# A change to a kernel

A Trainium2 kernel in raw Bass. Each change is traced through the code before it is run; then its result is given, and at the end why.

## The inputs

The reference program's inputs, by name, type and shape:

~~~text
x: float32 [16, 256, 128]
ctx_768: float32 [16, 64, 96]
mask_1x1xSxS2_bk0: bool [1, 1, 256, 64]
g_xattn: float32 [4]
g_ffn: float32 [4]
L0_xattn_Wq: float32 [128, 512]
L0_xattn_Wk: float32 [96, 512]
L0_xattn_Wv: float32 [96, 512]
L0_xattn_Wo: float32 [512, 128]
L0_xattn_bo: float32 [128]
L0_ffn_gate_w: float32 [8, 128]
L0_ffn_down_w: float32 [8, 64, 128]
L0_ffn_down_b: float32 [8, 64]
L0_ffn_up_w: float32 [8, 128, 64]
L0_ffn_up_b: float32 [8, 128]
L1_xattn_wq: float32 [128, 128]
L1_xattn_bq: float32 [128]
L1_xattn_wk: float32 [96, 128]
L1_xattn_bk: float32 [128]
L1_xattn_wv: float32 [96, 128]
L1_xattn_bv: float32 [128]
L1_xattn_wo: float32 [128, 128]
L1_xattn_bo: float32 [128]
L1_ffn_router_w: float32 [128, 8]
L1_ffn_router_b: float32 [8]
L1_ffn_we_gate: float32 [8, 128, 128]
L1_ffn_we_up: float32 [8, 128, 128]
L1_ffn_we_down: float32 [8, 128, 128]
L2_xattn_Wq: float32 [128, 1024]
L2_xattn_Wk: float32 [96, 1024]
L2_xattn_Wv: float32 [96, 1024]
L2_xattn_Wo: float32 [1024, 128]
L2_xattn_bo: float32 [128]
L2_ffn_gate_w: float32 [8, 128]
L2_ffn_gate_bias: float32 [8]
L2_ffn_w1: float32 [8, 128, 128]
L2_ffn_w3: float32 [8, 128, 128]
L2_ffn_w2: float32 [8, 128, 128]
L2_ffn_sw1: float32 [256, 128]
L2_ffn_sw3: float32 [256, 128]
L2_ffn_sw2: float32 [128, 256]
L3_xattn_ln_gamma: float32 [128]
L3_xattn_ln_beta: float32 [128]
L3_xattn_Wq: float32 [128, 1024]
L3_xattn_Wkv: float32 [96, 2048]
L3_xattn_Wo: float32 [1024, 128]
L3_xattn_bo: float32 [128]
L3_ffn_clip_x: float32 [1]
L3_ffn_clip_down: float32 [1]
L3_ffn_w_gate: float32 [352, 128]
L3_ffn_w_up: float32 [352, 128]
L3_ffn_w_down: float32 [128, 352]
~~~

## The kernel

This version passes the check below. Parts that the changes do not touch are left out, as marked.

~~~python
from contextlib import ExitStack
import concourse.bass as bass
from concourse import mybir
F32 = mybir.dt.float32
# ... lines 5 to 10 stand in the diff
ds = bass.ds
P = 128
BATCHES = 16
SEQ = 256
D = 128
KEYS = 64
DC = 96
TILES = BATCHES * SEQ // P
BANK = 512
# ... lines 20 to 26 stand in the diff
BIG = 3e38
class Layer:
    def __init__(self, l, H, dh, K, before):
        self.l, self.H, self.dh, self.K, self.scale = l, H, dh, K, dh ** -0.5
# ... lines 31 to 41 left out
ATTN = []
# ... lines 43 to 48 left out
class Signals:
    def __init__(self, sem):
        self.x_loaded = sem("x_loaded")
        self.small_loaded = sem("small_loaded")
# ... lines 53 to 56 left out
        self.f0_loaded = sem("f0_loaded")
# ... lines 58 to 79 left out
        self.bq_made = sem("bq_made")
# ... lines 81 to 98 left out
        self.out_done = sem("out_done")
# ... lines 100 to 106 left out
        self.xT2_evac = sem("xT2_evac")
        self.ctx_b_done = sem("ctx_b_done")
        self.g_done = sem("g_done")
# ... lines 110 to 139 stand in the diff
        self.w2_evac = sem("w2_evac")
        self.gu_done = sem("gu_done")
# ... lines 142 to 170 left out
def opening(step):
    for t in OPENING:
        step(t, t % 4, t // 4)
def beside(step, t, between):
    step(t, t % 4, t // 4, between)
# ... lines 176 to 189 left out
def done(eng, sem, n):
    if not isinstance(n, int) or n >= 0:
        eng.wait_ge(sem, n + 1)
# ... lines 193 to 198 left out
def flamingo_program(nc, io):
    with ExitStack() as ctx:
        def sb(name, shape, dt=F32):
            return ctx.enter_context(nc.sbuf_tensor(name, shape, dt))
        def ps(name, shape, dt=F32):
            return ctx.enter_context(nc.psum_tensor(name, shape, dt))
        def sem(name):
            return ctx.enter_context(nc.semaphore(name))
        S = [ps("S0", [P, 1024]), ps("S1", [P, 1024])]
        PT = ps("PT", [P, 1024])
        GV = ps("GV", [P, BANK])
        OX = ps("OX", [P, BANK])
# ... lines 211 to 216 left out
        xnT = sb("xnT", [P, TILES * P])
        ctxT = sb("ctxT", [P, BATCHES * KEYS])
        arena = sb("arena", [P, 12288])
        probs = arena[:, 0:4096].rearrange("p (n c) -> p n c", n=4)
        G = arena[:, 4096:8192].rearrange("p (n c) -> p n c", n=4)
# ... lines 222 to 232 left out
        ident = sb("ident", [P, P])
        ident_bf = sb("ident_bf", [P, P], BF16)
        ones = sb("ones", [P, P])
# ... lines 236 to 238 left out
        tg = sb("tg", [P, 8])
# ... lines 240 to 262 left out
        xn2 = sb("xn2", [P, 2, D])
        nmax = sb("nmax", [P, 2, 16])
# ... lines 265 to 286 stand in the diff
        rb = sb("rb", [P, TILES, 8])
        oh1 = sb("oh1", [P, TILES, 8])
        oh2 = sb("oh2", [P, TILES, 8])
        m1 = sb("m1", [P, TILES])
        m2 = sb("m2", [P, TILES])
        r1 = sb("r1", [P, TILES])
        r2 = sb("r2", [P, TILES])
        xn2T = ra[:, :, :].rearrange("p t e -> p (t e)").rearrange("p (n t) -> p n t", n=2)
        gate = sb("gate", [P, TILES, 10])
        moe1 = sb("moe1", [P, 3, 8, P])
# ... lines 297 to 304 stand in the diff
        w_high = sb("w_high", [P, 2 * 10 * P], F32R)
        w_low = sb("w_low", [P, 2 * 10 * P], F32R)
        hid = arena[:, 1024:2048].rearrange("p (a t) -> p a t", a=2)
# ... lines 308 to 337 left out
        def _(sp):
            def load(dst, src, sm):
                sp.dma_start(dst, src).then_inc(sm, 16)
            def attention_weights(a):
# ... lines 342 to 352 left out
                else:
                    sp.dma_start(wk_in[0:DC, 0:w], io[f"L{l}_xattn_{nm[1]}"]).then_inc(s.attn_w_loaded, 16)
                    sp.dma_start(wv_in[0:DC, 0:w], io[f"L{l}_xattn_{nm[2]}"]).then_inc(s.attn_w_loaded, 16)
                sp.dma_start(wo_in[:, 0:w].rearrange("p (c n) -> p c n", n=D),
                             io[f"L{l}_xattn_{nm[3]}"].rearrange("(c p) n -> p c n", p=P)).then_inc(s.attn_w_loaded, 16)
# ... lines 358 to 369 left out
            for l in range(1, 4):
                load(bo_in[:, l, :], io[f"L{l}_xattn_bo"].partition_broadcast(P), s.small_loaded)
            load(ln_g[:, :], io["L3_xattn_ln_gamma"].rearrange("(p a) -> p a", a=1), s.small_loaded)
            load(ln_b[:, :], io["L3_xattn_ln_beta"].rearrange("(p a) -> p a", a=1), s.small_loaded)
# ... lines 374 to 387 stand in the diff
            for n, w in enumerate(("w1", "w3", "w2")):
                load(moe2_in[:, n, 0:8, :], io["L2_ffn_" + w].rearrange("e f d -> f e d"), s.f2_loaded)
            load(moe2_in[:, 0, 8:10, :], io["L2_ffn_sw1"].rearrange("(e f) d -> f e d", f=P), s.f2_loaded)
# ... lines 391 to 401 left out
            for n in range(2):
                sp.wait_ge(stored[n], 16 * (GROUPS // 2))
        W_LOADS = [64, 160, 224, 288]
        @block.gpsimd
        def _(pool):
# ... lines 407 to 417 left out
            pool.affine_select(out=ident[:, :], in_=ident[:, :], compare_op=ALU.not_equal, fill=1.0, base=0,
                               pattern=[[-1, P]], channel_multiplier=1).then_inc(s.consts2, 1)
            pool.affine_select(out=hmask[:, :], in_=hmask[:, :], compare_op=ALU.is_ge, fill=0.0, base=0,
                               pattern=[[-8, 16]], channel_multiplier=1).then_inc(s.consts2, 1)
# ... lines 422 to 425 left out
            def attention(a):
                steps_of_layer = sum(TILES * (1 if b.l != 3 else 6) for b in ATTN[:a.l])
                per = 6 if a.l == 3 else 1
                def step(t, r, i, between=None):
# ... lines 430 to 468 left out
                    if a.l == 1 and r % 2 == 0 and is_batch(b):
                        par = ((r + 4) // 2) % 2
                        done(pool, s.scores_done, a.tile0 + 2 * b - 3)
                        src = kT[:, ds(b * KEYS, KEYS)].unsqueeze(1).to_broadcast([P, 16, KEYS])
# ... lines 473 to 476 left out
            def split(high, low, src, sm, n):
                pool.tensor_copy(high, src).then_inc(sm, 1)
                pool.wait_ge(sm, n + 1)
# ... lines 480 to 486 stand in the diff
                for g in range(2):
                    split_tokens(l, g, slice(g, g + 1))
                with pool.Fori(2, GROUPS) as g:
                    pool.wait_ge(s.gu_done, E * g + (K0 - E))
                    split_tokens(l, g, ds(g % 2, 1))
            pool.wait_ge(s.consts2, 4)
            pool.wait_ge(s.ctxT_evac, 2)
# ... lines 494 to 518 stand in the diff
            opening(step)
            steps(pool, step)
# ... lines 521 to 541 left out
            for g in range(2, GROUPS):
                xg = xnT[:, g * BANK:(g + 1) * BANK]
                done(pool, s.x_scaled, g)
                pool.tensor_scalar(xg, xg, MAGIC + QMAX, MAGIC - QMAX - 1.0, ALU.min, ALU.max).then_inc(s.xq_clamped, 1)
            over_partitions(1)
            def add_y(g, r):
                done(pool, s.y_mul, g)
                pool.tensor_tensor(x[:, ds(4 * g, 4), :], y[:, r, :, :], x[:, ds(4 * g, 4), :], ALU.add).then_inc(s.y_done, 1)
# ... lines 550 to 555 left out
        def _(act):
            for q in range(2):
                act.wait_ge(s.ctxT_done, q + 1)
                act.activation(ctxT[0:DC, BANK * q:BANK * q + BANK], S[0][0:DC, BANK * q:BANK * q + BANK], ACT.Copy).then_inc(s.ctxT_evac, 1)
            def gates():
                act.wait_ge(s.gates_loaded, GATES)
# ... lines 562 to 568 stand in the diff
                    act.wait_ge(s.wt_done, n + 1)
                    act.activation(wT[:, c, 0:P + 2 * K], wT_bank(c)[:, 0:P + 2 * K], ACT.Copy).then_inc(s.wt_evac, 1)
                if between:
                    between()
                if a.small:
# ... lines 574 to 579 stand in the diff
                        if out is M and a.small:
                            continue
                        act.wait_ge(s.m_done if out is M else s.mn_done, (a.md0 if out is M else a.mn0) + q + 1)
                        by_parity = out[0:K, 8 * q:8 * q + 8, :].rearrange("p (c e) d -> p e c d", e=2)
                        for e in range(2):
                            ins = act.activation(by_parity[:, e, :, :], banks[e][0:K, :].rearrange("p (c d) -> p c d", d=D), func, scale=scale)
                        ins.then_inc(sm, 1)
            def attention(a):
                routed, rt0 = a.l in (1, 2), TILES * (a.l - 1)
                def step(t, r, i, between=None):
                    n = t + 1
                    if is_tile(n):
                        done(act, s.sub_done, a.tile0 + n)
                        pr = probs[:, (r + 1) % 4, 0:a.H * KEYS]
                        act.activation(pr, pr, ACT.Exp).then_inc(s.exp_done, 1)
                    n = t + 3
                    if is_tile(n):
# ... lines 597 to 600 left out
                        dst = xT[:, (r + 3) % 2, :]
# ... lines 602 to 606 left out
                    if is_tile(n):
                        done(act, s.xT2_done, a.tile0 + n)
                        dst = xn2T[:, (r + 1) % 2, :] if routed else xnT[:, ds(n * P, P)]
# ... lines 610 to 614 left out
                    def filled(k):
                        if r % 2 == 1:
# ... lines 617 to 621 left out
                            dst = G[:, ds(2 * (pair % 2), 2), 256 * kk:256 * kk + 256]
# ... lines 623 to 635 left out
                    if is_tile(n):
                        for k in range(a.halves):
                            done(act, s.turned, a.half0 + a.halves * n + k)
                            done(act, s.out_done, a.tile0 + n - 2)
                            act.activation(pT[:, r % 2, BANK * k:BANK * k + BANK], PT[:, BANK * k:BANK * k + BANK],
                                           ACT.Copy).then_inc(s.turned_evac, 1)
                    if a.small and is_tile(t + 3):
                        done(act, s.q1_done, t + 3)
                        done(act, s.scores_done, a.tile0 + t + 1)
                        act.activation(qT[:, (r + 3) % 2, :], GV[:, 0:P], ACT.Identity, scale=a.scale, bias=bq_scaled[:, :]).then_inc(s.q1_evac, 1)
# ... lines 646 to 648 left out
                    if routed and is_tile(t - 3):
                        act.wait_ge(s.xT2_evac, a.tile0 + t - 2)
                        act.activation(xnT[:, ds((t - 3) * P, P)], xn2T[:, (r + 1) % 2, :], ACT.Copy).then_inc(s.xnT_copied, 1)
                return step
            prep(ATTN[0], gates)
# ... lines 654 to 687 stand in the diff
                    done(act, s.gu_done, k)
                    done(act, s.hid_done, k - 2)
                    act.activation(silu[:, e % 2, :], S[0][:, BANK * (e % 2):BANK * (e % 2) + BANK], ACT.Silu).then_inc(s.silu_done, 1)
# ... lines 691 to 695 left out
                for e in range(0, E, 2):
                    k = K0 + E * (GROUPS - 1) + e
                    one(k, e)
                    if e in OPENING_EXPERT:
# ... lines 700 to 708 stand in the diff
                act.activation(r2[:, :], r1[:, :], ACT.Exp).then_inc(s.route_exp, 1)
            prep(ATTN[2], second_exp)
            step2 = attention(ATTN[2])
            moe(1, step2)
            steps(act, step2)
            for q in range(8):
                act.wait_ge(s.w2_done, q + 1)
                n = P * min(4, 30 - 4 * q)
                dst = w_high[:, BANK * q:BANK * q + n] if q < 5 else moe2_down[:, 4 * q - 20:min(4 * q - 16, 10), :].rearrange("p e n -> p (e n)")
                act.activation(dst, S[0][:, BANK * (q % 2):BANK * (q % 2) + n], ACT.Copy).then_inc(s.w2_evac, 1)
            act.wait_ge(s.route_step, ROUTE["exp2_ready"])
            act.activation(ra[:, :, :], lg[:, :, :], ACT.Exp).then_inc(s.route_exp, 1)
# ... lines 721 to 724 left out
            for q in range(3):
                act.wait_ge(s.q_done, q + 1)
                act.activation(wq3[:, q, :, :].rearrange("p c n -> p (c n)"), S[q % 2][:, 0:384], ACT.Copy).then_inc(s.q_evac, 1)
# ... lines 728 to 730 left out
            def gate3(g):
                act.activation(xnT[:, ds(g * BANK, BANK)], xnT[:, ds(g * BANK, BANK)], ACT.Identity,
                               scale=sx[:, 1:2], bias=magic[:, :]).then_inc(s.x_scaled, 1)
            def integers_x(g):
# ... lines 735 to 738 left out
                act.activation(xq[:, ds(g, 1), :].rearrange("p a t -> p (a t)"), xnT[:, ds(g * BANK, BANK)], ACT.Identity,
                               bias=neg_magic[:, :]).then_inc(s.xq_made, 1)
            def silu_of(g, c):
                done(act, s.gu3_done, 3 * g + c)
                done(act, s.h3_done, 3 * (g - 1) + c)
                src = S[0][:, BANK * c:BANK * c + BANK] if c < 2 else PT[:, 0:BANK]
# ... lines 745 to 777 left out
        def _(dve):
            dve.memset(ctxT[DC:P, :], 1.0).then_inc(s.ctx_ones, 1)
            def prep(a):
                if a.l:
                    dve.wait_ge(s.add_row_made, 2 * a.l)
                dve.tensor_scalar(add_row[:, :], bo_in[:, a.l, :], tg[:, a.l:a.l + 1], 1.0 / a.H, ALU.mult, ALU.mult).then_inc(s.add_row_made, 1)
                dve.wait_ge(s.add_row_made, 2 * a.l + 1)
                row = N[DC:DC + 1, 0:a.H, :]
                bias = add_row[DC:DC + 1, :].unsqueeze(1).to_broadcast([1, a.H, D])
                if a.small:
                    dve.wait_ge(s.n_evac, a.mn0 + a.H // 8)
                    dve.tensor_tensor(row, row, bias, ALU.add).then_inc(s.add_row_made, 1)
                else:
                    dve.tensor_copy(row, bias).then_inc(s.add_row_made, 1)
            def attention(a):
                H = a.H
# ... lines 794 to 861 left out
            def top2(n, p, L, A, B, one, two, v1, v2, t1):
                bc = lambda v: v.unsqueeze(2).to_broadcast([p, n, 8])
                rv = rev[0:p, :].unsqueeze(1).to_broadcast([p, n, 8])
                route(dve.tensor_reduce(v1, L, AX.X, ALU.max))
                route(dve.tensor_tensor(A, L, bc(v1), ALU.is_equal))
                route(dve.tensor_tensor(A, A, rv, ALU.mult))
                route(dve.tensor_reduce(t1, A, AX.X, ALU.max))
                route(dve.tensor_tensor(one, A, bc(t1), ALU.is_equal))
                route(dve.scalar_tensor_tensor(out=B, in0=one, scalar=-BIG, in1=L, op0=ALU.mult, op1=ALU.add))
                route(dve.tensor_reduce(v2, B, AX.X, ALU.max))
                route(dve.tensor_tensor(A, B, bc(v2), ALU.is_equal))
                route(dve.tensor_tensor(A, A, rv, ALU.mult))
                route(dve.tensor_reduce(t1, A, AX.X, ALU.max))
                route(dve.tensor_tensor(two, A, bc(t1), ALU.is_equal))
            def at(name):
                assert ROUTE[name] == route_count[0], (name, route_count[0])
# ... lines 878 to 883 left out
            dve.wait_ge(s.small_loaded, SMALL)
# ... lines 885 to 891 left out
            steps(dve, step)
# ... lines 893 to 944 stand in the diff
            q = link(dve, s.q_step, [0])
            q(dve.tensor_reduce(q_max[:, 0:6], q_in[:, 0:2, :, :].rearrange("p a c d -> p (a c) d"), AX.X, ALU.max, apply_absolute_value=True))
# ... lines 947 to 950 left out
            q(dve.reciprocal(q_inv[:, 0:7], q_max[:, 0:7]))
            q(dve.tensor_scalar(row_d[:, :], ident[:, :], q_max[:, 6:7], tg[:, 7:8], ALU.mult, ALU.mult))
# ... lines 953 to 967 stand in the diff
            def moe(l, step):
# ... lines 969 to 1084 left out
            def scale_h(g):
                hv = hid3[:, 0:2, g * BANK:(g + 1) * BANK]
                dve.tensor_scalar(hv, hv, sx[:, 3:4], MAGIC, ALU.mult, ALU.add).then_inc(s.h_scaled, 1)
            def clamp_h(g):
                hv = hq[:, g % 2, :, :]
# ... lines 1090 to 1106 left out
        def _(pe):
            def mm(out, lhsT, rhs, start=True, stop=True):
                return pe.matmul(out, lhsT, rhs, start=start, stop=stop)
# ... lines 1110 to 1116 left out
            for n in range(8):
                ins = pe.transpose(S[0][0:DC, P * n:P * n + P], ctx_in[:, n, :], ident[:, :])
# ... lines 1119 to 1125 stand in the diff
                    pe.wait_ge(s.ctxT_evac, 2)
                for c in range(a.wchunks):
                    if c >= 4:
                        pe.wait_ge(s.wt_evac, a.prep0 + c - 3)
                    if c == 2 and a.l == 3:
                        pe.wait_ge(s.w2_evac, 8)
                        pe.wait_ge(s.w2_low, 5)
                    o = wT_bank(c)
                    pe.transpose(o[:, 0:P], wq_in[:, c * P:c * P + P], ident[:, :])
                    pe.transpose(o[:, P:P + K], wk_in[0:K, c * P:c * P + P], ident[0:K, 0:K])
                    pe.transpose(o[:, P + K:P + 2 * K], wv_in[0:K, c * P:c * P + P], ident[0:K, 0:K]).then_inc(s.wt_done, 1)
                pe.wait_ge(s.wt_evac, a.prep0 + min(a.wchunks, 4))
# ... lines 1138 to 1143 stand in the diff
                             for h in range(8 * q, 8 * q + 8)]
                    if q == 1:
                        pe.wait_ge(s.wt_evac, a.prep0 + a.wchunks)
                    if not a.small:
                        for h, cols, rows in heads:
                            ins = mm(m_banks[q][h % 2][0:K, cols], wT[rows, h // 2, P:P + K], wT[rows, h // 2, 0:P])
                        ins.then_inc(s.m_done, 1)
                    for h, cols, rows in heads:
                        if a.small:
                            ins = mm(n_banks[q][h % 2][0:K, cols], kvm[:, h, :], wo_in[:, 0:P])
                        else:
                            c = h // 2
                            ins = mm(n_banks[q][h % 2][0:K, cols], wT[rows, c, P + K:P + 2 * K], wo_in[rows, c * P:c * P + P])
                    ins.then_inc(s.mn_done, 1)
                if a.l == 0:
                    keep_busy(WARM_MN, S[0])
                pe.wait_ge(s.m_evac, a.mn0 + a.H // 8)
                pe.wait_ge(s.n_evac, a.mn0 + a.H // 8)
            def attention(a):
                H, K = a.H, a.K
                routed, rt0 = a.l in (1, 2), TILES * (a.l - 1)
                def step(t, r, i, between=None):
                    n = t + 2
                    if is_tile(n):
                        T, p = a.tile0 + n, r % 2
# ... lines 1169 to 1277 left out
                    if a.small and is_tile(t + 3):
# ... lines 1279 to 1283 left out
                        mm(GV[:, 0:P], wq1, xT[:, (r + 3) % 2, :]).then_inc(s.q1_done, 1)
# ... lines 1285 to 1295 left out
            step = attention(ATTN[0])
            opening(step)
# ... lines 1298 to 1368 stand in the diff
                        done(pe, sm, k - 2)
                        cols = slice(P * (E * n + e), P * (E * n + e) + P)
# ... lines 1371 to 1437 left out
            def gate_up3(g):
                done(pe, s.xq_made, g)
                rhs = xq[:, ds(g, 1), :].rearrange("p a t -> p (a t)")
                for c in range(3):
# ... lines 1442 to 1444 left out
                    mm(S[1][:, BANK * c:BANK * c + BANK] if c < 2 else PT[:, BANK:2 * BANK], wq3[:, 1, c, :], rhs).then_inc(s.gu3_done, 1)
# ... lines 1446 to 1457 left out
            pe.wait_ge(s.h3_done, 3 * GROUPS)
            down3(0, 0)
            down3(1, 1)
            with pe.Fori(1, 4) as i:
# ... lines 1462 to 1479 stand in the diff
def kernel(**inputs):
    import numpy as np
    import concourse.bacc as bacc
# ... lines 1483 to 1490 stand in the diff
    flamingo_program(nc, io)
    got = run_bass_kernel_spmd(nc, [arrays], core_ids=[0])
    return got.results[0]["out"]
~~~

## The check

Each version is built for the chip and then run in the instruction-level simulator with its race detector on. The run must end, and the outputs must be finite and agree with the reference within bounds. A version can fail by a data race, a semaphore race, a deadlock, NaN or inf, wrong values, a read of memory that it has not written, or a refusal by the build. The simulator fills memory that was never written with NaN and refuses most reads of bytes that still belong to an earlier tile. The race detector takes semaphore waits and drains, with what follows from them, as order. Queue order serves between TensorE's matmuls and transposes, except in the row-tile case below; on another engine it does not order a compute instruction's write after an earlier compute instruction's read, whatever the distance. It also counts as data races, when nothing orders them, two engines on one PSUM bank and 32-partition quadrant, reads included; two matmuls from different row tiles of one tiling mode into one bank and quadrant; and two Pool instructions in which different Q7 cores both read or both write the same 16 partitions, the cores being counted from each operand's start partition. A wait on an engine's compute instruction covers its earlier compute instructions. Most reads of SBUF or PSUM bytes last written under another tensor's name are refused, padding included.

## Change 1, to the kernel above

~~~diff
--- before.py
+++ after.py
@@ -5,6 +5,7 @@
 BF16 = mybir.dt.bfloat16
 F32R = mybir.dt.float32r
 U8 = mybir.dt.uint8
+I32 = mybir.dt.int32
 ALU = mybir.AluOpType
 ACT = mybir.ActivationFunctionType
 AX = mybir.AxisListType
@@ -20,7 +21,8 @@
 GROUPS = TILES // 4
 EPS = 1e-5
 EXPERTS = 8
-UP0 = 2 * EXPERTS * P
+BN = 64
+OPENING_BATCH = {12: -5, 13: -4, 14: -3}
 MAGIC = 12582912.0
 QMAX = 127.0
 NEG = -1e30
@@ -110,30 +112,26 @@
         self.g_evac = sem("g_evac")
         self.v_done = sem("v_done")
         self.v_evac = sem("v_evac")
-        self.w0_done = sem("w0_done")
-        self.w0_evac = sem("w0_evac")
-        self.w0_low = sem("w0_low")
         self.f0_logits = sem("f0_logits")
-        self.f0_lg = sem("f0_lg")
         self.f0_exp = sem("f0_exp")
-        self.f0_router_T = sem("f0_router_T")
+        self.f0_picks_T = sem("f0_picks_T")
+        self.f0_gates_T = sem("f0_gates_T")
+        self.f0_idx = sem("f0_idx")
         self.f0_T_evac = sem("f0_T_evac")
         self.f0_cols = sem("f0_cols")
+        self.f0_cols_evac = sem("f0_cols_evac")
+        self.wd_made = sem("wd_made")
+        self.wu_made = sem("wu_made")
         self.up0_done = sem("up0_done")
         self.act0_done = sem("act0_done")
-        self.gated0_done = sem("gated0_done")
         self.down0_done = sem("down0_done")
         self.x0_done = sem("x0_done")
         self.router_done = sem("router_done")
         self.router_evac = sem("router_evac")
         self.xnT_copied = sem("xnT_copied")
-        self.sel_step = sem("sel_step")
         self.w2_low = sem("w2_low")
         self.route_exp = sem("route_exp")
         self.route_step = sem("route_step")
-        self.gwT_done = sem("gwT_done")
-        self.gwT_evac = sem("gwT_evac")
-        self.gates_made = sem("gates_made")
         self.x_split = sem("x_split")
         self.w_split = sem("w_split")
         self.w2_done = sem("w2_done")
@@ -265,22 +263,20 @@
         zsum = sb("zsum", [P, 2, 16])
         zinv = sb("zinv", [P, 2, 16])
         pT = sb("pT", [P, 2, 1024])
-        w0 = sb("w0", [P, 8, P])
-        h0 = arena[:, 0:4096].rearrange("p (a j t) -> p a j t", a=2, j=4)
-        db_in = sb("db_in", [4, P])
+        wd_all = sb("wd_all", [P, EXPERTS * BN])
+        wd_sel = arena[:, 2048:4096].rearrange("p (b c) -> p b c", b=BATCHES)
+        wu_sel = arena[:, 8192:10240].rearrange("p (b d) -> p b d", b=BATCHES)
+        h0 = arena[:, 7168:8192].rearrange("p (a t) -> p a t", a=4)
+        db_in = sb("db_in", [8, BN])
         upb_in = sb("upb_in", [8, D])
-        gw_in = sb("gw_in", [8, 2, D])
-        gw_db = sb("gw_db", [P, 20])
-        gwT = gw_db[:, 0:16].rearrange("p (a e) -> p a e", a=2)
-        db_col = gw_db[:, 16:20]
+        gwT = sb("gwT", [P, 2, 8])
         router_w = sb("router_w", [P, 8])
         router_b = sb("router_b", [P, 8])
         gbias = sb("gbias", [P, 8])
         pooled = sb("pooled", [P, BATCHES])
-        sel_e = pT[0:8, 0, 0:512].rearrange("p (j n) -> p j n", j=4)
-        w0T = sb("w0T", [8, BATCHES])
-        w0col = sb("w0col", [P, 4, BATCHES])
-        w0bias = arena[0:8, 8192:10240].rearrange("p (b d) -> p b d", b=BATCHES)
+        picks0 = sb("picks0", [1, 2, BATCHES], I32)
+        w0T = sb("w0T", [8, 3, BATCHES])
+        w0col = sb("w0col", [P, 2, BATCHES])
         rev = sb("rev", [P, 8])
         lg = sb("lg", [P, TILES, 8])
         ra = sb("ra", [P, TILES, 8])
@@ -297,8 +293,7 @@
         moe2_flat = sb("moe2_flat", [P, 5120])
         moe2_in = moe2_flat[:, 0:3840].rearrange("p (a e n) -> p a e n", a=3, e=10)
         moe2_down = moe2_flat[:, 3840:5120].rearrange("p (e n) -> p e n", e=10)
-        down_in = moe2_flat[:, 3840:4352].rearrange("p (j d) -> p j d", j=4)
-        up_in = moe2_flat[:, 4352:4864].rearrange("p (j n) -> p j n", j=4)
+        wu_all = moe2_flat[:, 3840:4864]
         silu = arena[:, 0:1024].rearrange("p (a t) -> p a t", a=2)
         xh = sb("xh", [P, 2, BANK], F32R)
         xl = sb("xl", [P, 2, BANK], F32R)
@@ -374,14 +369,14 @@
             load(bq_in[:, :], io["L1_xattn_bq"].rearrange("(p a) -> p a", a=1), s.small_loaded)
             load(router_b[:, :], io["L1_ffn_router_b"].partition_broadcast(P), s.small_loaded)
             load(gbias[:, :], io["L2_ffn_gate_bias"].partition_broadcast(P), s.small_loaded)
-            load(gw_in[:, 0, :], io["L0_ffn_gate_w"], s.small_loaded)
-            load(gw_in[:, 1, :], io["L2_ffn_gate_w"], s.small_loaded)
+            load(gwT[:, :, :].rearrange("p a e -> p (a e)"), io["gates_T"], s.small_loaded)
             load(mask_in[:, :, :], io["mask_1x1xSxS2_bk0"].rearrange("a b (h p) k -> p (a b h) k", p=P), s.small_loaded)
             sp.wait_ge(s.consts2, 4)
-            load(down_in[:, :, :], io["L0_ffn_down_w"].rearrange("(j e) c d -> (e c) j d", e=2), s.f0_loaded)
-            load(up_in[:, :, :].rearrange("p j (e c) -> p (j e) c", e=2), io["L0_ffn_up_w"].rearrange("e d c -> d e c"), s.f0_loaded)
+            load(wd_all[:, :], io["L0_down_T"], s.f0_loaded)
+            for n in range(2):
+                load(wu_all[BN * n:BN * n + BN, :], io["L0_up_T"], s.f0_loaded)
             load(upb_in[:, :], io["L0_ffn_up_b"], s.f0_loaded)
-            load(db_in[:, :], io["L0_ffn_down_b"].rearrange("(j e) c -> j (e c)", e=2), s.f0_loaded)
+            load(db_in[:, :], io["L0_ffn_down_b"], s.f0_loaded)
             for n, w in enumerate(("we_gate", "we_up", "we_down")):
                 load(moe1[:, n, :, :], io["L1_ffn_" + w].rearrange("e d f -> d e f"), s.f1_loaded)
             load(router_w[:, :], io["L1_ffn_router_w"], s.f1_loaded)
@@ -480,7 +475,7 @@
                 pool.tensor_tensor(low, src, high.bitcast(F32), ALU.subtract).then_inc(sm, 1)
             def split_tokens(l, g, par):
                 split(xh[:, par, :].rearrange("p a t -> p (a t)"), xl[:, par, :].rearrange("p a t -> p (a t)"),
-                      xnT[:, ds(g * BANK, BANK)], s.x_split, 2 * (GROUPS * l + g))
+                      xnT[:, ds(g * BANK, BANK)], s.x_split, 2 * (GROUPS * (l - 1) + g))
             def moe_splits(l):
                 E, K0 = ffn_tiles[l], k0[l]
                 pool.wait_ge(s.xnT_copied, TILES * l)
@@ -494,25 +489,19 @@
             step = attention(ATTN[0])
             opening(step)
             steps(pool, step)
-            pool.wait_ge(s.out_done, TILES)
-            pool.memset(sel_e[:, :, :], 1.0).then_inc(s.sel_step, 1)
-            pool.wait_ge(s.sel_step, 1)
-            pool.affine_select(out=sel_e[:, :, :], in_=sel_e[:, :, :], compare_op=ALU.is_ge, fill=0.0, base=0,
-                               pattern=[[P, 4], [1, P]], channel_multiplier=-64).then_inc(s.sel_step, 1)
-            pool.wait_ge(s.sel_step, 2)
-            pool.affine_select(out=sel_e[:, :, :], in_=sel_e[:, :, :], compare_op=ALU.is_ge, fill=0.0, base=63,
-                               pattern=[[-P, 4], [-1, P]], channel_multiplier=64).then_inc(s.sel_step, 1)
-            pool.wait_ge(s.xT2_evac, TILES)
-            for g in range(2):
-                split_tokens(0, g, slice(g, g + 1))
             pool.wait_ge(s.g_done, ATTN[1].gfill0)
             pool.wait_ge(s.attn_w_loaded, W_LOADS[1])
             pool.tensor_copy(wq1, wq_in[:, 0:P]).then_inc(s.wq1_copied, 1)
+            pool.wait_ge(s.out_done, TILES)
+            pool.wait_ge(s.f0_loaded, F0)
+            pool.wait_ge(s.f0_idx, 1)
+            for b in range(BATCHES):
+                for k in range(2):
+                    e = pool.value_load(picks0[0:1, k, b:b + 1], min_val=0, max_val=EXPERTS - 1)
+                    ins = pool.tensor_copy(wd_sel[:, b, BN * k:BN * k + BN], wd_all[:, ds(e * BN, BN)])
+                ins.then_inc(s.wd_made, 1)
             pool.wait_ge(s.f1_loaded, 64)
             split(w_high[:, 0:2 * EXPERTS * P], w_low[:, 0:2 * EXPERTS * P], moe1[:, 0:2, :, :].rearrange("p a e n -> p (a e n)"), s.w_split, 0)
-            with pool.Fori(2, GROUPS) as g:
-                pool.wait_ge(s.up0_done, 4 * g - 4)
-                split_tokens(0, g, ds(g % 2, 1))
             pool.wait_ge(s.m_evac, ATTN[2].mn0)
             pool.wait_ge(s.mn_done, ATTN[2].mn0)
             step = attention(ATTN[1])
@@ -562,7 +551,7 @@
                 act.activation(tg[:, :], gates_in[:, :], ACT.Tanh).then_inc(s.tg_made, 1)
                 act.activation(sig[:, :], clip_in[:, :], ACT.Exp, scale=-1.0).then_inc(s.sig_exp, 1)
                 act.wait_ge(s.tg_made, 1)
-            def prep(a, between=None):
+            def prep(a, between=None, columns=None):
                 K = a.K
                 for c in range(a.wchunks):
                     n = a.prep0 + c
@@ -574,6 +563,8 @@
                     for q in range(2):
                         act.wait_ge(s.kT_done, q + 1)
                         act.activation(kT[:, BANK * q:BANK * q + BANK], S[0][:, BANK * q:BANK * q + BANK], ACT.Copy).then_inc(s.m_evac, 1)
+                if columns:
+                    columns()
                 for q in range(a.H // 8):
                     for out, banks, sm, func, scale in ((M, m_banks[q], s.m_evac, ACT.Copy, a.scale),
                                                         (N, n_banks[q], s.n_evac, ACT.Identity, tg[0:K, a.l:a.l + 1])):
@@ -654,34 +645,29 @@
             step = attention(ATTN[0])
             opening(step)
             steps(act, step)
-            for q in range(2):
-                act.wait_ge(s.w0_done, q + 1)
-                dst = w_high[:, UP0:UP0 + BANK] if q == 0 else w0[:, 4:8, :].rearrange("p j n -> p (j n)")
-                act.activation(dst, S[0][:, BANK * q:BANK * q + BANK], ACT.Copy).then_inc(s.w0_evac, 1)
-            act.wait_ge(s.gwT_done, 1)
-            act.activation(gw_db[:, :], GV[:, 0:20], ACT.Copy).then_inc(s.gwT_evac, 1)
-            act.wait_ge(s.f0_logits, 1)
-            act.activation(lg[0:16, 0, :], OX[0:16, 0:8], ACT.Copy, scale=1.0 / SEQ).then_inc(s.f0_lg, 1)
             act.wait_ge(s.route_step, ROUTE["exp0_ready"])
-            act.activation(ra[0:16, 0, :], lg[0:16, 1, :], ACT.Exp).then_inc(s.f0_exp, 1)
-            prep(ATTN[1])
-            act.wait_ge(s.f0_router_T, 1)
-            act.activation(w0T[:, :], OX[0:8, 0:BATCHES], ACT.Copy).then_inc(s.f0_T_evac, 1)
-            act.wait_ge(s.f0_cols, 1)
-            act.activation(w0col[:, :, :].rearrange("p j b -> p (j b)"), GV[:, 0:64], ACT.Copy).then_inc(s.f0_T_evac, 1)
-            act.wait_ge(s.f0_loaded, 64)
-            def gelu(g, r):
-                for j in range(4):
-                    done(act, s.up0_done, 4 * g + j)
-                    if j == 0:
-                        done(act, s.down0_done, g - 2)
-                    act.activation(h0[:, r, j, :], S[j // 2][:, BANK * (j % 2):BANK * (j % 2) + BANK], ACT.Gelu,
-                                   bias=db_col[:, j:j + 1]).then_inc(s.act0_done, 1)
-            gelu(0, 0)
-            gelu(1, 1)
-            with act.Fori(1, 4) as i:
-                gelu(2 * i, 0)
-                gelu(2 * i + 1, 1)
+            act.activation(lg[0:16, 1, :], lg[0:16, 0, :], ACT.Exp, accum_out=r1[0:16, 0:1]).then_inc(s.f0_exp, 1)
+            def second_exp0():
+                act.wait_ge(s.route_step, ROUTE["second0_ready"])
+                act.activation(r2[0:16, 0:1], m2[0:16, 0:1], ACT.Exp).then_inc(s.f0_exp, 1)
+            def columns0():
+                act.wait_ge(s.f0_gates_T, 1)
+                act.activation(w0T[:, :, :].rearrange("p a b -> p (a b)"), PT[0:8, 0:3 * BATCHES], ACT.Copy).then_inc(s.f0_T_evac, 1)
+                act.wait_ge(s.f0_cols, 1)
+                act.activation(w0col[:, :, :].rearrange("p a b -> p (a b)"), PT[:, BANK:BANK + 2 * BATCHES], ACT.Copy).then_inc(s.f0_cols_evac, 1)
+            prep(ATTN[1], second_exp0, columns0)
+            step1 = attention(ATTN[1])
+            def gelu(b):
+                done(act, s.up0_done, b)
+                done(act, s.down0_done, b - 4)
+                act.activation(h0[:, b % 4, :], S[b // 2 % 2][:, BANK * (b % 2):BANK * (b % 2) + SEQ], ACT.Gelu,
+                               bias=w0col[:, 1, b:b + 1]).then_inc(s.act0_done, 1)
+            act.wait_ge(s.bq_made, 1)
+            for b in range(BATCHES):
+                if b in OPENING_BATCH:
+                    beside(step1, OPENING_BATCH[b], lambda: gelu(b))
+                else:
+                    gelu(b)
             def moe(l, step):
                 E, K0 = ffn_tiles[l], k0[l]
                 def one(k, e):
@@ -700,9 +686,6 @@
                         beside(step, OPENING_EXPERT[e], lambda: one(k + 1, e + 1))
                     else:
                         one(k + 1, e + 1)
-            act.wait_ge(s.bq_made, 1)
-            step1 = attention(ATTN[1])
-            opening(step1)
             steps(act, step1)
             def second_exp():
                 act.wait_ge(s.route_step, ROUTE["exp1_ready"])
@@ -893,52 +876,57 @@
             dve.wait_ge(s.xT2_evac, TILES)
             route(dve.tensor_reduce(pooled[:, :], token_sum[:, :].rearrange("p (b t) -> p b t", b=BATCHES), AX.X, ALU.add))
             at("pooled")
-            dve.wait_ge(s.w0_evac, 1)
-            dve.tensor_tensor(w_low[:, UP0:UP0 + BANK], S[0][:, 0:BANK], w_high[:, UP0:UP0 + BANK].bitcast(F32),
-                              ALU.subtract).then_inc(s.w0_low, 1)
-            dve.wait_ge(s.f0_lg, 1)
-            L, E0, G0, Z0 = lg[0:16, 0:1, :], lg[0:16, 1:2, :], ra[0:16, 0:1, :], lg[0:16, 2:3, :]
-            u = lambda v: v[0:16, 0:1]
-            bc0 = lambda v: u(v).unsqueeze(2).to_broadcast([16, 1, 8])
-            route(dve.tensor_reduce(u(m1), L, AX.X, ALU.max))
-            route(dve.tensor_tensor(E0, L, bc0(m1), ALU.subtract))
+            dve.wait_ge(s.f0_logits, 1)
+            E0, A0, B0, Z0 = lg[0:16, 0, :], rb[0:16, 0, :], rb[0:16, 1, :], lg[0:16, 2, :]
+            one, two, rv = oh1[0:16, 0, :], oh2[0:16, 0, :], rev[0:16, :]
+            first, second, total, e2 = (v[0:16, 0:1] for v in (m1, m2, r1, r2))
+            W12, T12 = lg[0:16, 3, 0:2], lg[0:16, 3, 2:4]
+            route(dve.tensor_reduce(first, OX[0:16, 0:8], AX.X, ALU.max))
+            route(dve.tensor_scalar(E0, OX[0:16, 0:8], first, 1.0 / SEQ, ALU.subtract, ALU.mult))
             at("exp0_ready")
+            route(dve.scalar_tensor_tensor(out=A0, in0=E0, scalar=0.0, in1=rv, op0=ALU.is_equal, op1=ALU.mult))
+            route(dve.tensor_reduce(T12[:, 0:1], A0, AX.X, ALU.max))
+            route(dve.tensor_scalar(one, A0, T12[:, 0:1], None, ALU.is_equal))
+            route(dve.scalar_tensor_tensor(out=B0, in0=one, scalar=-BIG, in1=E0, op0=ALU.mult, op1=ALU.add))
+            route(dve.tensor_reduce(second, B0, AX.X, ALU.max))
+            at("second0_ready")
+            route(dve.scalar_tensor_tensor(out=A0, in0=B0, scalar=second, in1=rv, op0=ALU.is_equal, op1=ALU.mult))
+            route(dve.tensor_reduce(T12[:, 1:2], A0, AX.X, ALU.max))
+            at("picked0")
+            route(dve.tensor_scalar(two, A0, T12[:, 1:2], None, ALU.is_equal))
+            dve.wait_ge(s.f0_exp, 2)
+            route(dve.scalar_tensor_tensor(out=total, in0=total, scalar=1e-8, in1=e2, op0=ALU.mult, op1=ALU.add))
+            route(dve.tensor_scalar(total, total, 1.0, None, ALU.add))
+            route(dve.reciprocal(first, total))
+            route(dve.tensor_scalar(W12[:, 0:1], first, tg[0:16, 4:5], None, ALU.mult))
+            route(dve.tensor_tensor(W12[:, 1:2], W12[:, 0:1], e2, ALU.mult))
+            route(dve.tensor_scalar(Z0, one, W12[:, 0:1], None, ALU.mult))
+            route(dve.scalar_tensor_tensor(out=Z0, in0=two, scalar=W12[:, 1:2], in1=Z0, op0=ALU.mult, op1=ALU.add))
+            for k in range(2):
+                route(dve.tensor_scalar(ra[0:16, 2 * k:2 * k + 2, :].rearrange("p a e -> p (a e)"), ident[0:16, 0:16], W12[:, k:k + 1], None, ALU.mult))
+            at("gates0")
+            dve.wait_ge(s.f0_picks_T, 1)
+            dve.tensor_scalar(picks0[:, :, :].rearrange("p a b -> p (a b)"), GV[0:1, 0:32], -1.0, 8.0, ALU.mult, ALU.add).then_inc(s.f0_idx, 1)
             a1 = ATTN[1]
             dve.tensor_scalar(bq_scaled[:, :], bq_in[:, :], a1.scale, None, ALU.mult).then_inc(s.bq_made, 1)
             dve.wait_ge(s.wt_evac, a1.prep0 + 1)
             dve.tensor_tensor(kvm[:, :, :], wT[:, 0, P + a1.K:P + 2 * a1.K].unsqueeze(1).to_broadcast([P, 16, a1.K]),
                               hmask[:, :].unsqueeze(2).to_broadcast([P, 16, a1.K]), ALU.mult).then_inc(s.kvm_made, 1)
-            dve.wait_ge(s.f0_exp, 1)
-            route(dve.tensor_reduce(u(r1), G0, AX.X, ALU.add))
-            route(dve.reciprocal(u(r2), u(r1)))
-            route(dve.tensor_tensor(Z0, G0, bc0(r2), ALU.mult))
-            top2(1, 16, Z0, rb[0:16, 0:1, :], rb[0:16, 1:2, :], oh1[0:16, 0:1, :], oh2[0:16, 0:1, :], u(m1), u(m2), u(r1))
-            route(dve.tensor_tensor(u(r1), u(m1), u(m2), ALU.add))
-            route(dve.tensor_scalar(u(r1), u(r1), 1e-8, None, ALU.add))
-            route(dve.reciprocal(u(r2), u(r1)))
-            route(dve.tensor_tensor(oh1[0:16, 0:1, :], oh1[0:16, 0:1, :], oh2[0:16, 0:1, :], ALU.add))
-            route(dve.tensor_tensor(Z0, Z0, oh1[0:16, 0:1, :], ALU.mult))
-            route(dve.tensor_scalar(Z0, Z0, u(r2), tg[0:16, 4:5], ALU.mult, ALU.mult))
-            at("gates0")
-            dve.wait_ge(s.f0_T_evac, 1)
-            dve.wait_ge(s.f0_loaded, 64)
-            dve.tensor_tensor(w0bias[:, :, :], upb_in[:, :].unsqueeze(1).to_broadcast([8, BATCHES, D]),
-                              w0T[:, :].unsqueeze(2).to_broadcast([8, BATCHES, D]), ALU.mult).then_inc(s.gates_made, 1)
-            dve.wait_ge(s.f0_T_evac, 2)
-            def scale0(g, r):
-                for j in range(4):
-                    done(dve, s.act0_done, 4 * g + j)
-                    for q in range(2):
-                        hv = h0[:, r, j, 256 * q:256 * q + 256]
-                        ins = dve.tensor_scalar(hv, hv, w0col[:, j, ds(2 * g + q, 1)], None, ALU.mult)
-                    ins.then_inc(s.gated0_done, 1)
-            def add0(g, r):
-                done(dve, s.down0_done, g)
-                xg = x[:, ds(4 * g, 4), :].rearrange("p t d -> p (t d)")
-                dve.tensor_tensor(xg, PT[:, BANK * r:BANK * r + BANK], xg, ALU.add).then_inc(s.x0_done, 1)
-            scale0(0, 0)
-            scale0(1, 1)
-            add0(0, 0)
+            dve.wait_ge(s.f0_loaded, F0)
+            dve.wait_ge(s.f0_idx, 1)
+            dve.wait_ge(s.f0_cols_evac, 1)
+            def up_weights(b):
+                for k in range(2):
+                    rows = slice(BN * k, BN * k + BN)
+                    e = dve.value_load(picks0[0:1, k, b:b + 1], min_val=0, max_val=EXPERTS - 1)
+                    ins = dve.tensor_scalar(wu_sel[rows, b, :], wu_all[rows, ds(e * D, D)], w0col[rows, 0, b:b + 1], None, ALU.mult)
+                ins.then_inc(s.wu_made, 1)
+            def add0(b):
+                done(dve, s.down0_done, b)
+                xb = x[:, 2 * b:2 * b + 2, :].rearrange("p t d -> p (t d)")
+                dve.tensor_tensor(xb, PT[:, BANK * (b % 2):BANK * (b % 2) + SEQ], xb, ALU.add).then_inc(s.x0_done, 1)
+            for b in range(3):
+                up_weights(b)
             prep(ATTN[1])
             dve.wait_ge(s.f3_loaded, 80)
             dve.wait_ge(s.sig_exp, 1)
@@ -953,15 +941,18 @@
             q(dve.tensor_scalar(sig[:, :], sig[:, :], 1.0, None, ALU.add))
             q(dve.reciprocal(sig[:, :], sig[:, :]))
             q(dve.tensor_scalar(sig[:, :], sig[:, :], 1.0 / QMAX, None, ALU.mult))
-            with dve.Fori(1, 4) as i:
-                scale0(2 * i, 0)
-                add0(2 * i - 1, 1)
-                scale0(2 * i + 1, 1)
-                add0(2 * i, 0)
             step1 = attention(ATTN[1])
-            opening(step1)
-            add0(GROUPS - 1, 1)
-            dve.wait_ge(s.x0_done, GROUPS)
+            for b in range(BATCHES):
+                def batch():
+                    if b + 3 < BATCHES:
+                        up_weights(b + 3)
+                    add0(b)
+                if b in OPENING_BATCH:
+                    dve.wait_ge(s.x0_done, b)
+                    beside(step1, OPENING_BATCH[b], batch)
+                else:
+                    batch()
+            dve.wait_ge(s.x0_done, BATCHES)
             steps(dve, step1)
             def bct(v):
                 return v.unsqueeze(2).to_broadcast([P, TILES, 8])
@@ -1119,7 +1110,7 @@
                 if n % 4 == 3:
                     ins.then_inc(s.ctxT_done, 1)
             keep_busy(WARM_WEIGHTS, OX)
-            def prep(a):
+            def prep(a, between=None):
                 K = a.K
                 pe.wait_ge(s.attn_w_loaded, W_LOADS[a.l])
                 if a.l == 0:
@@ -1138,6 +1129,7 @@
                 if a.small:
                     for q in range(2):
                         mm(S[0][:, BANK * q:BANK * q + BANK], wk_in[0:K, 0:P], ctxT[0:K, BANK * q:BANK * q + BANK]).then_inc(s.kT_done, 1)
+                    between()
                     pe.wait_ge(s.kvm_made, 1)
                 for q in range(a.H // 8):
                     heads = [(h, slice(P * (h // 2 % 4), P * (h // 2 % 4) + P), slice(64 * (h % 2), 64 * (h % 2) + 64))
@@ -1298,71 +1290,61 @@
             steps(pe, step)
             pe.wait_ge(s.mask_made, 5)
             pe.wait_ge(s.xT2_evac, TILES)
-            pe.wait_ge(s.f0_loaded, 64)
+            pe.wait_ge(s.f0_loaded, F0)
             pe.wait_ge(s.small_loaded, SMALL)
-            for q in range(2):
-                for j in range(4):
-                    src = down_in[:, j, :] if q == 0 else up_in[:, j, :]
-                    ins = pe.transpose(S[0][:, BANK * q + P * j:BANK * q + P * j + P], src, ident[:, :])
-                ins.then_inc(s.w0_done, 1)
-            for n in range(2):
-                ins = pe.transpose(GV[:, 8 * n:8 * n + 8], gw_in[:, n, :], ident[0:8, 0:8])
-            pe.transpose(GV[:, 16:20], db_in[:, :], ident[0:4, 0:4]).then_inc(s.gwT_done, 1)
-            pe.wait_ge(s.gwT_evac, 1)
             pe.wait_ge(s.route_step, ROUTE["pooled"])
             mm(OX[0:16, 0:8], pooled[:, :], gwT[:, 0, :]).then_inc(s.f0_logits, 1)
-            pe.wait_ge(s.w0_evac, 2)
-            pe.wait_ge(s.w0_low, 1)
-            pe.wait_ge(s.f0_lg, 1)
-            prep(ATTN[1])
-            pe.wait_ge(s.route_step, ROUTE["gates0"])
-            pe.transpose(OX[0:8, 0:BATCHES], lg[0:16, 2, :], ident[0:16, 0:16]).then_inc(s.f0_router_T, 1)
-            pe.wait_ge(s.f0_T_evac, 1)
-            pe.wait_ge(s.sel_step, 3)
-            for j in range(4):
-                ins = mm(GV[:, 16 * j:16 * j + 16], sel_e[:, j, :], w0T[:, :])
-            ins.then_inc(s.f0_cols, 1)
-            def up0(g, r):
-                pe.wait_ge(s.x_split, 2 * g + 2)
-                for j in range(4):
-                    done(pe, s.act0_done, 4 * (g - 1) + j)
-                    o = S[j // 2][:, BANK * (j % 2):BANK * (j % 2) + BANK]
-                    cols = slice(UP0 + P * j, UP0 + P * j + P)
-                    mm(o, w_low[:, cols], xh[:, r, :], stop=False)
-                    mm(o, w_high[:, cols], xl[:, r, :], start=False, stop=False)
-                    mm(o, w_high[:, cols], xh[:, r, :], start=False).then_inc(s.up0_done, 1)
-            def down0(g, r):
-                done(pe, s.gated0_done, 4 * g + 3)
-                done(pe, s.x0_done, g - 2)
-                for q in range(4):
-                    o = PT[:, BANK * r + P * q:BANK * r + P * q + P]
-                    for j in range(4):
-                        mm(o, h0[:, r, j, P * q:P * q + P], w0[:, 4 + j, :], start=(j == 0), stop=False)
-                    ins = mm(o, ones[0:8, :], w0bias[:, ds(2 * g + q // 2, 1), :].rearrange("p a d -> p (a d)"), start=False)
+            def gates0():
+                pe.wait_ge(s.route_step, ROUTE["picked0"])
+                for k in range(2):
+                    ins = pe.transpose(GV[0:1, 16 * k:16 * k + 16], lg[0:16, 3, 2 + k:3 + k], ident[0:16, 0:16])
+                ins.then_inc(s.f0_picks_T, 1)
+                pe.wait_ge(s.route_step, ROUTE["gates0"])
+                for n, v in enumerate((oh1[0:16, 0, :], oh2[0:16, 0, :], lg[0:16, 2, :])):
+                    ins = pe.transpose(PT[0:8, 16 * n:16 * n + 16], v, ident[0:16, 0:16])
+                ins.then_inc(s.f0_gates_T, 1)
+                pe.wait_ge(s.f0_T_evac, 1)
+                for k in range(2):
+                    rows = slice(BN * k, BN * k + BN)
+                    mm(PT[rows, BANK:BANK + 16], ones[0:16, 0:BN], ra[0:16, 2 * k:2 * k + 2, :].rearrange("p a e -> p (a e)"))
+                    ins = mm(PT[rows, BANK + 16:BANK + 32], db_in[:, :], w0T[:, k, :])
+                ins.then_inc(s.f0_cols, 1)
+                pe.wait_ge(s.f0_idx, 1)
+            prep(ATTN[1], gates0)
+            pe.wait_ge(s.f0_cols_evac, 1)
+            def up0(b):
+                pe.wait_ge(s.wd_made, b + 1)
+                done(pe, s.act0_done, b - 4)
+                mm(S[b // 2 % 2][:, BANK * (b % 2):BANK * (b % 2) + SEQ], wd_sel[:, b, :], xnT[:, SEQ * b:SEQ * b + SEQ]).then_inc(s.up0_done, 1)
+            def down0(b):
+                o = BANK * (b % 2)
+                pe.wait_ge(s.wu_made, b + 1)
+                done(pe, s.act0_done, b)
+                done(pe, s.x0_done, b - 2)
+                mm(PT[:, o:o + SEQ].rearrange("p (q d) -> p q d", q=2), w0T[:, 2, b:b + 1].to_broadcast([8, P]),
+                   upb_in[:, :].unsqueeze(1).to_broadcast([8, 2, D]), stop=False)
+                for q in range(2):
+                    ins = mm(PT[:, o + P * q:o + P * q + P], h0[:, b % 4, P * q:P * q + P], wu_sel[:, b, :], start=False, stop=q == 1)
                 ins.then_inc(s.down0_done, 1)
-            up0(0, 0)
-            up0(1, 1)
-            pe.wait_ge(s.gates_made, 1)
-            down0(0, 0)
-            up0(2, 0)
-            down0(1, 1)
-            up0(3, 1)
-            down0(2, 0)
-            with pe.Fori(2, 4) as i:
-                up0(2 * i, 0)
-                down0(2 * i - 1, 1)
-                up0(2 * i + 1, 1)
-                down0(2 * i, 0)
-            down0(GROUPS - 1, 1)
             pe.wait_ge(s.wq1_copied, 1)
             step1 = attention(ATTN[1])
-            opening(step1)
-            pe.wait_ge(s.x0_done, GROUPS)
+            for b in range(3):
+                up0(b)
+            for b in range(BATCHES):
+                def batch():
+                    if b + 3 < BATCHES:
+                        up0(b + 3)
+                    down0(b)
+                if b in OPENING_BATCH:
+                    beside(step1, OPENING_BATCH[b], batch)
+                else:
+                    batch()
+            pe.wait_ge(s.x0_done, BATCHES)
             def moe(l, step, down_w):
                 E, K0 = ffn_tiles[l], k0[l]
                 def gate_up(k, g, e):
                     if e == 0:
-                        pe.wait_ge(s.x_split, 2 * GROUPS * l + 2 * g + 2)
+                        pe.wait_ge(s.x_split, 2 * GROUPS * (l - 1) + 2 * g + 2)
                     par = slice(g % 2, g % 2 + 1) if isinstance(g, int) else ds(g % 2, 1)
                     high, low = (v[:, par, :].rearrange("p a t -> p (a t)") for v in (xh, xl))
                     for n, sm in enumerate((s.silu_done, s.hid_done)):
@@ -1462,18 +1444,19 @@
                 for r in range(2):
                     down3(2 * i + r, r)
 GATES = 5 * 16
-SMALL = 11 * 16
+SMALL = 10 * 16
+F0 = 5 * 16
 WARM_UP, WARM_WEIGHTS, WARM_MN, WARM_DRAIN = 8, 2, 6, 2
-ROUTE = {"pooled": 1, "exp0_ready": 3, "gates0": 23, "exp1_ready": 36, "exp2_ready": 45}
+ROUTE = {"pooled": 1, "exp0_ready": 3, "second0_ready": 8, "picked0": 10, "gates0": 20, "exp1_ready": 33, "exp2_ready": 42}
 Q3 = {"inverses": 6, "weights": 10, "x_scale": 3, "h_scale": 3 + GROUPS + 2}
 _INS = ["x", "ctx_768", "mask_1x1xSxS2_bk0", "g_xattn", "g_ffn",
         "L0_xattn_Wq", "L0_xattn_Wk", "L0_xattn_Wv", "L0_xattn_Wo", "L0_xattn_bo",
-        "L0_ffn_gate_w", "L0_ffn_down_w", "L0_ffn_down_b", "L0_ffn_up_w", "L0_ffn_up_b",
+        "L0_ffn_down_b", "L0_ffn_up_b",
         "L1_xattn_wq", "L1_xattn_bq", "L1_xattn_wk", "L1_xattn_bk", "L1_xattn_wv", "L1_xattn_bv",
         "L1_xattn_wo", "L1_xattn_bo",
         "L1_ffn_router_w", "L1_ffn_router_b", "L1_ffn_we_gate", "L1_ffn_we_up", "L1_ffn_we_down",
         "L2_xattn_Wq", "L2_xattn_Wk", "L2_xattn_Wv", "L2_xattn_Wo", "L2_xattn_bo",
-        "L2_ffn_gate_w", "L2_ffn_gate_bias", "L2_ffn_w1", "L2_ffn_w3", "L2_ffn_w2", "L2_ffn_sw1", "L2_ffn_sw3",
+        "L2_ffn_gate_bias", "L2_ffn_w1", "L2_ffn_w3", "L2_ffn_w2", "L2_ffn_sw1", "L2_ffn_sw3",
         "L2_ffn_sw2",
         "L3_xattn_ln_gamma", "L3_xattn_ln_beta", "L3_xattn_Wq", "L3_xattn_Wkv", "L3_xattn_Wo", "L3_xattn_bo",
         "L3_ffn_clip_x", "L3_ffn_clip_down", "L3_ffn_w_gate", "L3_ffn_w_up", "L3_ffn_w_down"]
@@ -1483,8 +1466,15 @@
     from concourse.bass_utils import run_bass_kernel_spmd
     nc = bacc.Bacc("TRN2", target_bir_lowering=False, num_devices=1)
     arrays, io = {}, {}
+    laid_out = {
+        "gates_T": np.concatenate([np.asarray(inputs["L0_ffn_gate_w"]).T, np.asarray(inputs["L2_ffn_gate_w"]).T], axis=1),
+        "L0_down_T": np.asarray(inputs["L0_ffn_down_w"]).transpose(2, 0, 1).reshape(D, EXPERTS * BN),
+        "L0_up_T": np.asarray(inputs["L0_ffn_up_w"]).transpose(2, 0, 1).reshape(BN, EXPERTS * D),
+    }
     for name in _INS:
-        a = np.ascontiguousarray(inputs[name])
+        laid_out[name] = inputs[name]
+    for name in laid_out:
+        a = np.ascontiguousarray(laid_out[name])
         arrays[f"in_{name}"] = a
         io[name] = nc.dram_tensor(f"in_{name}", a.shape, mybir.dt.from_np(a.dtype), kind="ExternalInput").ap()
     io["out"] = nc.dram_tensor("out", (BATCHES, SEQ, D), F32, kind="ExternalOutput").ap()
~~~

### Trace

1. Hunks in order.
 - Names: `I32`, `BN`, `OPENING_BATCH`; `UP0` goes.
 - Signals: w0, f0_lg, f0_router_T, gated0, sel, gwT and gates_made go; picks_T, gates_T, idx, cols_evac, wd_made and wu_made come.
 - SBUF: `wd_all`, `wu_all`, `wd_sel` (arena 2048:4096), `wu_sel` (8192:10240), `h0` (7168:8192), `gwT`, `picks0`, `w0T`, `w0col`.
 - Loads: host-transposed weights, `F0`=80, `SMALL`=160.
 - Pool: `x_split` renumbered; copies into `wd_sel`.
 - ACT: exps, `columns0`, `gelu` per batch.
 - DVE: new top-2, `up_weights`, `add0` per batch.
 - PE: `gates0` inside prep, `up0`/`down0` per batch.
 - `ROUTE`, `_INS` and host arrays.

2. Loads. Two `gw_in` loads become one `gates_T` load, so small loads go 11 to 10, matching `SMALL`. f0 loads are `wd_all`, two for `wu_all`, `upb_in` and `db_in`: 5×16=80=`F0`. Shapes: `L0_down_T` is [128,512] and `L0_up_T` is [64,1024] into each partition half. Every wait asks for the full total, so a partial DMA count cannot release it. `wu_all` covers columns 3840:4864 of `moe2_flat`, outside the `moe2_in` loads 0:3840. ACT's later `moe2_down` write follows the layer 0 work through `x0_done` and PE. Closed.

3. `ROUTE`. pooled 1; reduce 2; E0 3; A0 4; max 5; one 6; B0 7; second 8; A0 9; max 10; two 11; total 12, 13; reciprocal 14; W1 15; W2 16; Z0 17, 18; diagonals 19, 20. This gives 3, 8, 10 and 20 as declared. The later marks all fall by 3 (36 to 33, 45 to 42), as gates0 does (23 to 20). The `at` asserts hold.

4. Is the arithmetic the same? E0=(L-max)/256, so the best logit gives exactly 0. With p=e/total, p1/(p1+p2+1e-8) = 1/(1+e2+1e-8·total), which steps 12 to 14 build; W2=W1·e2. `picks0 = 8 - rev` is the expert if `rev` is 8..1; its fill is left out. `w0T` holds the two one-hots and the weighted gates. `db_in.T @ w0T[:,k,:]` gives the chosen bias, and `w0T[:,2,b]` broadcast times `upb_in` gives the weighted bias. The gate sits on `wu_sel`, after gelu as before. Values agree.

5. Can prep deadlock? ACT's first exp needs mark 3, which needs `f0_logits`. `second_exp0` needs mark 8, reached without a further ACT result. PE does wT, kT, waits 10, transposes picks, waits 20; DVE reaches 20 after `f0_exp` 2, already issued. ACT evacuates kT, then `columns0` meets `f0_gates_T`. PE waits `f0_T_evac`, then makes columns and waits `f0_idx`, which DVE gives after `f0_picks_T`. DVE then makes kvm, so PE's `kvm_made` clears. `up_weights` waits `f0_cols_evac`, ahead of the N evacuations on ACT. No cycle.

6. PSUM in `gates0`. Picks in GV: DVE reads them and PE waits `f0_idx` before n matmuls. PT bank 0: PE waits `f0_T_evac`. PT bank 1: ACT's read is awaited only after the n matmuls (`n_evac` at the end of prep, then `f0_cols_evac`). Could the n matmuls land there? The list `n_banks` is left out. It cannot be settled from the printed lines; the wait after prep guards `down0`. Similarly, PE no longer waits for the OX logits read before prep's first transposes, and `wT_bank` is left out; layer 3's `w2_evac` wait at c==2 ties later chunks to S[0], and OX is not printed as one of its banks. No conflict is shown.

7. Start flags. In PT bank 1, the one-matrix product and bias product write disjoint columns, neither accumulating later. In `down0` the bias matmul starts all 256 columns, then two matmuls per bank add with start=False. On the Trainium skill's PSUM page the first clears the bank's bits and sets them on its columns, and the last flag has no effect, so both halves accumulate. Stationary step 0 is within the column-step range the TensorE page gives for fast load, and the dtype is fp32 anyway.

8. S ring. Batch b uses `S[b//2 % 2]`, bank b%2: b=0..3 take four banks, 4 returns to the first. `done(pe, s.act0_done, b-4)`: b=4 waits 1, b=15 waits 12. `h0[b%4]`: gelu(4) waits `down0_done` 1. PT: down0(2) waits `x0_done` 1. First, middle and last trips agree. kT in S[0] is released by `m_evac` at the end of prep.

9. Weights. Pool increments `wd_made` once per batch on its second copy; a wait covers the first. `wd_sel` never repeats a slot. Pool waits `out_done` 32 first, so layer 0 probs reads by PE are finished. DVE does the same with `wu_made`; rows 64:128 have input, output and scalar in the same quadrant. `value_load` on both engines follows `f0_idx`, so `picks0` has been written. PE waits `wd_made` b+1 and `wu_made` b+1.

10. Opening overlap: b=12, 13, 14 run beside t=-5, -4, -3. DVE waits `x0_done` 12 before tile 0, so its x is final. Scores belong to n=t+2, at most -1, so probs slots 2 and 3 remain `wd_sel`. After batch 15 both PE and DVE wait `x0_done` 16. Does Pool's layer 1 fill hit `h0`, which is G slot 3? Its wait for b=0 is 30 scores, already met, so it may run alongside; its destination is left out. ACT's printed `filled` writes slots 0:2 for pair 0. Two alternating batch slots by `par` need not reach slot 3. No overlap is shown. Whether OPENING holds exactly these three t is also left out.

11. `x_split`: layer 1 now starts at 0; Pool's `GROUPS*(l-1)+g` and PE's `2*GROUPS*(l-1)+2g+2` agree (group 0 waits 2; layer 2 group 0 waits 18). The removed layer 0 splits leave no reader. `xnT` for layer 0 is covered by `xT2_evac` 32.

12. `r1`, `r2`: ACT writes both, DVE reads after `f0_exp` 2. `ra` aliases `xn2T`; its PE read ends before `f0_cols`, which precedes the opening. Names stay within one tensor. SBUF shrinks.

13. Weighing: no failing line appears. The riskiest new access is `h0` in G slot 3 beside the opening fills; `done(act, s.down0_done, b - 4)` and the `x0_done` 16 waits close its printed part. A pass is forecast, with residual risk of a race in the unprinted bank and fill lines.

Verdict before the run: it passes the check (chance of passing: 66 in 100).

### Result

The version passed the check. It also gave the right result on a Trainium2 chip.

## Why change 1 passed

A near version failed with a data race:

~~~text
PsumBankConflict: PSUM bank conflict (core 0): DVE READ(PT) and the earlier PE WRITE(PT) both use PSUM bank 4, partitions 0-31, and nothing orders them: the earlier instruction is PE instruction #521 and engine DVE is only synchronized with PE instructions through #518.
Prior Instruction I-9139 :  PE Matmult out=[dt.float32@PT_set+32:[[1024, 8], [1, 16]]] in=[dt.float32@ident_set:[[128, 16], [1, 16]], dt.float32@lg_set+16:[[256, 16], [1, 8]]] start_tensor_calc=True stop_tensor_calc=True is_transpose=True tile_size=(32, 32) tile_position=(0, 0)  update:S[f0_gates_T]++1
[cut]
~~~

From that version to this one:

~~~diff
--- before.py
+++ after.py
@@ -907,5 +907,5 @@
             at("gates0")
             dve.wait_ge(s.f0_picks_T, 1)
-            dve.tensor_scalar(picks0[:, :, :].rearrange("p a b -> p (a b)"), PT[0:1, 64:96], -1.0, 8.0, ALU.mult, ALU.add).then_inc(s.f0_idx, 1)
+            dve.tensor_scalar(picks0[:, :, :].rearrange("p a b -> p (a b)"), GV[0:1, 0:32], -1.0, 8.0, ALU.mult, ALU.add).then_inc(s.f0_idx, 1)
             a1 = ATTN[1]
             dve.tensor_scalar(bq_scaled[:, :], bq_in[:, :], a1.scale, None, ALU.mult).then_inc(s.bq_made, 1)
@@ -1298,5 +1298,5 @@
                 pe.wait_ge(s.route_step, ROUTE["picked0"])
                 for k in range(2):
-                    ins = pe.transpose(PT[0:1, 64 + 16 * k:80 + 16 * k], lg[0:16, 3, 2 + k:3 + k], ident[0:16, 0:16])
+                    ins = pe.transpose(GV[0:1, 16 * k:16 * k + 16], lg[0:16, 3, 2 + k:3 + k], ident[0:16, 0:16])
                 ins.then_inc(s.f0_picks_T, 1)
                 pe.wait_ge(s.route_step, ROUTE["gates0"])
@@ -1310,4 +1310,5 @@
                     ins = mm(PT[rows, BANK + 16:BANK + 32], db_in[:, :], w0T[:, k, :])
                 ins.then_inc(s.f0_cols, 1)
+                pe.wait_ge(s.f0_idx, 1)
             prep(ATTN[1], gates0)
             pe.wait_ge(s.f0_cols_evac, 1)
@@ -1324,5 +1325,5 @@
                    upb_in[:, :].unsqueeze(1).to_broadcast([8, 2, D]), stop=False)
                 for q in range(2):
-                    ins = mm(PT[:, o + P * q:o + P * q + P], h0[:, b % 4, P * q:P * q + P], wu_sel[:, b, :], start=False)
+                    ins = mm(PT[:, o + P * q:o + P * q + P], h0[:, b % 4, P * q:P * q + P], wu_sel[:, b, :], start=False, stop=q == 1)
                 ins.then_inc(s.down0_done, 1)
             pe.wait_ge(s.wq1_copied, 1)
~~~

The deciding rule, from the check's statement and the Trainium skill's PSUM page: two engines on one bank and 32-partition quadrant need an order, even at disjoint columns.

The place that could most easily break is the read of the picks. DVE reaches mark `gates0` before it reads them, so `pe.wait_ge(s.route_step, ROUTE["gates0"])` releases the three gate transposes into `PT[0:8, 0:48]` without that read being done. The only order is `f0_picks_T`, which covers the pick transposes.

In the near version the picks also lay in PT, at columns 64 to 95 of the same bank. The message fits: the prior write is at `PT_set+32`, reads `lg_set+16` and updates `f0_gates_T`, so it is the third gate transpose, PE #521. DVE is synchronized through #518, which by count is the second pick transpose. The DVE read is not printed; it is likely `picks0`'s `tensor_scalar`.

Here `GV[0:1, 0:32]` puts the picks in another bank, so gate transposes and read may overlap. `pe.wait_ge(s.f0_idx, 1)` then holds PE's later work until the read of GV has ended. That wait alone, with the picks still in PT, would come too late (not run).

The trace in hindsight. Step 6 came nearest: it names GV and the `f0_idx` wait, but not that the gate transposes may run during the read, so that the separate bank is what matters.

Step 13 is false: "the `x0_done` 16 waits close its printed part". Those waits follow batch 15, whereas the opening steps run beside batches 12 to 14, and `done(act, s.down0_done, b - 4)` only paces gelu's own slots. For ACT's printed fill, `2 * (pair % 2)` would decide: pair 0 takes slots 0 and 1, and `h0` is slot 3; the lines that say whether ACT fills in this layer, and for which pair beside these batches, are left out.

Steps 6 and 10 rest on left-out lines: `n_banks`, `wT_bank`, Pool's fill destination and `OPENING`; "need not reach slot 3" is a guess. The simulator's pass settles these for its detector, and the chip run gave the right result.

To carry over. When small results are put into a PSUM bank, check whether the writer's next instructions reach that bank and quadrant before the other engine's read ends; a wait on a mark which the reader passes before its read does not order them.
